# A change to a kernel

A Trainium2 kernel in raw Bass. Each change is traced through the code before it is run; then its result is given, and at the end why.

## The inputs

The reference program's inputs, by name, type and shape:

~~~text
L0_attn_x: float32 [4, 1024, 128]
L0_attn_in_proj_w: float32 [2, 512, 128]
L0_attn_conv_w: float32 [2, 256, 4]
L0_attn_conv_b: float32 [2, 256]
L0_attn_x_proj_w: float32 [2, 40, 256]
L0_attn_dt_proj_w: float32 [2, 256, 8]
L0_attn_dt_proj_b: float32 [2, 256]
L0_attn_A_log: float32 [2, 256, 16]
L0_attn_D: float32 [2, 256]
L0_attn_out_proj_w: float32 [2, 128, 256]
L0_ffn_Wq: float32 [16, 128, 64]
L0_ffn_Wk: float32 [16, 128, 64]
L0_ffn_Wv: float32 [16, 8, 128, 64]
L0_ffn_Wo: float32 [16, 8, 64, 128]
L0_ffn_Wsel_v: float32 [16, 8, 128]
L0_ffn_Wsel_o: float32 [16, 8, 128]
L0_ffn_ln1_g: float32 [128]
L0_ffn_ln1_b: float32 [128]
L0_ffn_ln2_g: float32 [128]
L0_ffn_ln2_b: float32 [128]
L0_ffn_W1: float32 [128, 512]
L0_ffn_b1: float32 [512]
L0_ffn_W2: float32 [512, 128]
L0_ffn_b2: float32 [128]
L1_attn_Wqkv: float32 [384, 128]
L1_attn_Wo: float32 [128, 128]
L1_attn_log_xi: float32 [16]
L1_attn_pi_gate_logit: float32 [16]
L1_attn_e_gate_logit: float32 [16]
L1_ffn_ln1_g: float32 [128]
L1_ffn_ln1_b: float32 [128]
L1_ffn_ln2_g: float32 [128]
L1_ffn_ln2_b: float32 [128]
L1_ffn_wq: float32 [128, 128]
L1_ffn_bq: float32 [128]
L1_ffn_wk: float32 [128, 128]
L1_ffn_bk: float32 [128]
L1_ffn_wv: float32 [128, 128]
L1_ffn_bv: float32 [128]
L1_ffn_wo: float32 [128, 128]
L1_ffn_bo: float32 [128]
L1_ffn_gate_w: float32 [128, 8]
L1_ffn_gate_b: float32 [8]
L1_ffn_w1: float32 [8, 128, 512]
L1_ffn_b1: float32 [8, 512]
L1_ffn_w2: float32 [8, 512, 128]
L1_ffn_b2: float32 [8, 128]
~~~

## The kernel

This version passes the check below. Parts that the changes do not touch are left out, as marked.

~~~python
import numpy as np
import concourse.bass as bass
from concourse import mybir
from contextlib import ExitStack
F32 = mybir.dt.float32
BF16 = mybir.dt.bfloat16
ALU = mybir.AluOpType
ACT = mybir.ActivationFunctionType
AX = mybir.AxisListType
NB = 4
L = 1024
NT = 8
D = 128
EPS = 1e-5
class Tally:
    def __init__(self, steps):
        self.at, seen = {}, {}
# ... lines 18 to 34 left out
    def empty(self, e, step):
        if self.turn[step] > 1:
            e.wait_ge(self.read[self.q[step]], self.turn[step] - 1)
    def filled(self, e, step):
        e.wait_ge(self.full[self.q[step]], self.turn[step])
    def taken(self, e, step):
        e.wait_ge(self.read[self.q[step]], self.turn[step])
    def fill(self, step):
        return self.full[self.q[step]], 1
    def take(self, step):
        return self.read[self.q[step]], 1
# ... lines 46 to 49 left out
        self.q, self.place, self.before, self.reader, self.turn = {}, {}, {}, {}, {}
        at, count, seen = 0, {"v": 0, "s": 0}, [{"v": 0, "s": 0} for _ in range(n)]
        for k, (step, width, reader) in enumerate(uses):
# ... lines 53 to 63 left out
    def empty(self, e, step):
        for reader, count in self.before[step].items():
            if count:
                e.wait_ge(self.read[reader], count)
    def filled(self, e, step):
        e.wait_ge(self.full, self.place[step])
    def taken(self, e, step):
        e.wait_ge(self.read[self.reader[step]], self.turn[step])
    def fill(self, step):
        return self.full, 1
    def take(self, step):
        return self.read[self.reader[step]], 1
# ... lines 76 to 78 left out
    def up(self):
        self.n += 1
        return self.sem, 1
    def wait(self):
        self.e.wait_ge(self.sem, self.n)
class Common:
    def __init__(self, nc, ctx):
# ... lines 86 to 88 left out
        self.ps = ctx.enter_context(nc.psum_tensor("ps", [128, 4096], F32))
        self.ident = sb("ident", [128, 128])
        self.identb = sb("identb", [128, 128], BF16)
        self.st = sb("ln_stats", [128, NT, 6])
        self.mv = sb("ln_mean_var", [128, NT, 2])
        self.rs = sb("ln_small", [128, 8, NT])
        self.X = sb("X", [128, NB * NT, D])
# ... lines 96 to 99 left out
        self.var_done, self.root_done = sem("var_done"), sem("root_done")
        self.norms = {}
        self.phase_done = sem("phase_done")
        self.own_v, self.own_a, self.own_g = sem("own_v"), sem("own_a"), sem("own_g")
        self.stored = sem("stored")
        self.own_count = self.own_count_a = 0
    def batch(self, b):
        return self.X[:, b * NT:(b + 1) * NT, :]
# ... lines 108 to 111 left out
def flat(t):
    return t.rearrange("p a d -> p (a d)")
# ... lines 114 to 117 left out
def row_stats(c, v, own, src, norm):
    S = c.rs
    for i in range(NT):
        v.bn_stats(c.st[:, i, :], src[:, i, :]).then_inc(*own.up())
    own.wait()
    for i in range(NT):
        v.bn_aggr(c.mv[:, i, :], c.st[:, i, :]).then_inc(*own.up())
    own.wait()
    v.tensor_scalar(S[:, 0, :], c.mv[:, :, 1], EPS, None, ALU.add, ALU.bypass).then_inc(c.var_done, 1)
    v.wait_ge(c.root_done, norm)
    v.reciprocal(S[:, 2, :], S[:, 1, :]).then_inc(*own.up())
    own.wait()
    v.tensor_tensor(S[:, 3, :], S[:, 2, :], S[:, 2, :], ALU.mult).then_inc(*own.up())
    own.wait()
    v.tensor_tensor(S[:, 4, :], S[:, 3, :], S[:, 0, :], ALU.mult).then_inc(*own.up())
    own.wait()
    v.tensor_scalar(S[:, 5, :], S[:, 4, :], -0.5, 1.5, ALU.mult, ALU.add).then_inc(*own.up())
# ... lines 135 to 143 stand in the diff
                              ALU.subtract, ALU.mult)
        if i == NT - 1:
            ins.then_inc(*(done or own.up()))
class Mamba:
# ... lines 148 to 150 left out
    def __init__(self, nc, ctx, room, c, W):
        self.c, self.W = c, W
        sb = lambda name, shape, dt=F32: room.enter_context(nc.sbuf_tensor("m_" + name, shape, dt))
# ... lines 154 to 159 left out
        self.mv, self.rs = sb("mv", [128, NB * NT, 2]), sb("rs", [128, 8, NB * NT])
        self.XN = sb("XN", [128, NT, 128])
# ... lines 162 to 195 left out
        at = {}
# ... lines 197 to 199 left out
        at[5], at[6] = [("dt", n, 1)], [("dt_t", n, 1), ("ln", n, 1)]
        at[8], at[9] = [("soft", n, 1)], [("soft_t", n, 1)]
        at[17] = [("gate", n, 0)]
# ... lines 203 to 251 left out
        for step, slot in self.first():
# ... lines 253 to 279 left out
        for step in (("gate", N - 1, 1), ("post", N - 1), ("post_t", N - 1)):
# ... lines 281 to 300 left out
    def stats(self, v, own, b0, b1, count):
        c, at = self.c, slice(b0 * NT, b1 * NT)
        S = self.rs[:, :, at]
        for b in range(b0, b1):
            v.wait_ge(c.x_in[b], 16)
            own.wait()
            for i in range(NT):
                v.bn_stats(c.st[:, i, :], c.batch(b)[:, i, :]).then_inc(*own.up())
            own.wait()
            for i in range(NT):
                v.bn_aggr(self.mv[:, b * NT + i, :], c.st[:, i, :]).then_inc(*own.up())
        own.wait()
        v.tensor_scalar(S[:, 0, :], self.mv[:, at, 1], EPS, None, ALU.add, ALU.bypass).then_inc(c.var_done, count)
        v.wait_ge(c.root_done, 1 if b0 == 0 else NB)
        v.reciprocal(S[:, 2, :], S[:, 1, :]).then_inc(*own.up())
# ... lines 316 to 329 left out
        for dst, src in ((self.w_cb[:, :, :], W["m_cb"]), (self.w_c[:, :, :, :], W["m_c"]),
                         (self.w_dt[0:32, :, :], W["m_dt"]),
                         (self.w_db[:, :, :], W["m_db"]), (self.w_a[:, :, :, :], W["m_a"]),
                         (self.w_d[:, :, :], W["m_d"]), (self.w_o[:, :, :, :], W["m_o"])):
            sp.dma_start(dst, src).then_inc(self.weights_in, 16)
        for step in self.steps:
# ... lines 336 to 363 left out
        for step in self.steps:
# ... lines 365 to 452 left out
    def scalar(self, s):
        c, r = self.c, self.r
        own = Own(s, c.own_a)
        s.wait_ge(c.ident_in, 16)
        s.activation(c.identb[:, :], c.ident[:, :], ACT.Copy).then_inc(c.identb_done, 1)
        for step in self.steps:
# ... lines 459 to 522 left out
            elif kind == "dt_t":
# ... lines 524 to 529 left out
                s.activation(self.R[h][:, :], ps, ACT.Relu, bias=self.w_db[:, l, h:h + 1]).then_inc(*r.take(fill))
# ... lines 531 to 536 left out
            elif kind == "soft_t":
                h, fill = step[2], ("soft", n, step[2])
                r.filled(s, fill)
                if n > 0:
                    kept, in_psum, _ = self.last_units(n - 1, h)
# ... lines 542 to 563 left out
    def vector(self, v):
        c, r = self.c, self.r
        own = Own(v, c.own_v)
        for step in self.steps:
# ... lines 568 to 599 left out
            elif kind == "soft_t":
# ... lines 601 to 603 left out
                if n > 0:
                    kept, _, by_pool = self.last_units(n - 1, h)
# ... lines 606 to 626 left out
            elif kind == "post_t" and self.items[n][1] == 1:
                Xb, fill = flat(c.batch(self.items[n][0])), ("post", n)
                r.filled(v, fill)
                v.tensor_tensor(Xb, Xb, r.ap(fill), ALU.add).then_inc(*r.take(fill))
# ... lines 631 to 640 left out
        for step in self.steps:
# ... lines 642 to 657 left out
def interleave(main, side, per=None):
    owed = 0.0
    for says in main:
        owed += says if per is None else per
        while owed >= 1:
            owed -= 1
            if next(side, StopIteration) is StopIteration:
                owed = -1e9
    for _ in side:
        pass
# ... lines 668 to 695 stand in the diff
    if n < 3 or 8 <= n < 11:
        for hh in range(2):
            at = 64 * hh + base
            e.dma_start(k[at:at + 3, :, :].bitcast(F32), W["n_ones"]).then_inc(done, 16)
    if n < 8:
        for side, dst in enumerate((q, k)):
            for hh in range(2):
                src = c.pieces[side, g].rearrange("(p c k) n -> c k p n", c=2, k=12)
                e.dma_start(dst[64 * hh + 48:64 * hh + 60, :, :], src[hh]).then_inc(done, 16)
    e.wait_ge(c.parts_out, 32 * (s + 1))
    for i, (qa, ka) in enumerate(PRODUCTS):
        for part, dst in ((qa, q), (3 + ka, k)):
            src = c.parts[s % 2, 64 * g:64 * g + 64, part, :].rearrange("(p c r) n -> c r p n", c=2, r=8)
            for hh in range(2):
                at = 64 * hh + 8 * i
                e.dma_start(dst[at:at + 8, :, :], src[hh]).then_inc(done, 16)
class SwitchHead:
    NORMS = 4
    def __init__(self, nc, ctx, room, c, W):
# ... lines 715 to 721 left out
        c.parts = nc.dram_tensor("n_parts", (2, 128, 6, L), BF16, kind="Internal").ap()
        c.pieces = nc.dram_tensor("n_pieces", (2, 2, 96, L), BF16, kind="Internal").ap()
# ... lines 724 to 729 left out
        self.lnp, self.b1 = sb("lnp", [128, 5, 128]), sb("b1", [128, 4])
# ... lines 731 to 739 left out
        self.XN = sb("XN", [128, NT, 128])
        self.OUTT, self.TA = [sb(f"OUTT{u}", [128, L]) for u in range(2)], sb("TA", [128, 2, L])
# ... lines 742 to 747 left out
        self.TT, self.TG = sb("TT", [128, 512]), sb("TG", [128, 3, 512])
# ... lines 749 to 751 left out
        self.P = [self.TMP[:, u * 1024:(u + 1) * 1024] for u in range(4)]
        dram = lambda name, shape, dt: nc.dram_tensor(name, shape, dt, kind="Internal").ap()
# ... lines 754 to 759 stand in the diff
        self.RG = self.TT[:, 0:512]
        tile = lambda u: flat(c.Y[:, u * NT:(u + 1) * NT, :])
        self.Y0, self.Y1, self.RT = tile(0), tile(1), self.TG[:, 0:2, :].rearrange("p a n -> p (a n)")
# ... lines 763 to 767 left out
        ring = ("rows", "gate", "gate_t", "qk", "v", "row", "max_t", "col", "sums", "bcast", "f_t", "f_rows",
                "f_up", "f_down", "d_rows", "d_qk", "d_qk2", "d_v")
        self.r = Ring(nc, ctx, "s_psum", [PS[:, u * 1024:(u + 1) * 1024] for u in range(3)],
                      [s for s in self.steps if s[0] in ring])
        norms = [s for s in self.steps if s[0] in ("norm", "f_ln1", "f_ln2", "d_norm")]
        self.norm = {s: self.NORMS + i + 1 for i, s in enumerate(norms)}
        for name in ("consts_in", "selg_in", "selg_done", "zeroed", "ln_chain", "ln_out", "top_v", "own_top", "b2_done", "spill_out", "top_done", "gt_hi",
                     "gt_mid", "gt_res", "gt_lo", "gates_out", "gv_out", "raw_done", "swap_in", "turn_done",
                     "rope_done", "wq_in", "wv_in", "gvj_in", "v_done", "mm_done", "m_s", "m_v", "m_in", "values_done",
                     "add_done", "o_done", "recip_done", "ot_done", "gs_in", "wo_in", "onto_done", "outt_done", "wf_in", "xn_in", "aff_done",
                     "t_in", "t_s", "t_v", "ij_in", "d_f", "d_hi", "d_mid", "d_lo", "d_res"):
            self.__setattr__(name, ctx.enter_context(nc.semaphore("s_" + name)))
    def order(self):
        out = []
        self.out = out
        out.extend([("weights_q", 0, 0), ("weights_v", 0, 0)])
        self.due, rows, vs = [], self.rows(), chain(*(self.v(k) for k in range(1, 8 * NB)))
        for _ in self.norm_pieces("norm", 0):
            pass
        out.extend([("consts", 0), ("rows", 0), ("gate", 0, 0)])
        self.qk(0, 0)
        out.extend([("top_a", 0, 0, 0), ("top_b", 0, 0, 0)])
        self.qk(0, 1)
        out.extend([("top_c", 0, 0, 0), ("top_d", 0, 0, 0), ("gv_store", 0), ("gates_of", 0, 0),
                    ("gates_first", 0)])
        for _ in range(16):
            next(rows)
        out.extend(self.due)
        self.due.clear()
        for t, _ in enumerate(self.v(0)):
            if t % 4 == 0:
                self.qk(1, t // 4)
# ... lines 800 to 805 stand in the diff
                ahead = chain(self.prelude(b + 1) if b + 1 < NB else self.tables(), self.ffn(b - 1) if b > 0 else iter(()),
                              self.decay() if b + 1 == NB else iter(()))
            if m % 64 == 56:
                for _ in ahead:
                    pass
            if m < 8:
                self.turn(m, rows, vs, first)
# ... lines 813 to 821 stand in the diff
    def turn(self, m, rows, vs, ahead):
        out, (b, j), d = self.out, self.pair(m // 8), m % 8
        part = lambda late: ((m - late) // 4, (m - late) % 4)
        due = lambda late: 0 <= (m - late) // 4 < 16 * NB
        if b < NB:
# ... lines 827 to 830 left out
            out.extend(("col", b, j, i // 8, i % 8) for i in (2 * d, 2 * d + 1))
            next(rows, None)
            next(rows, None)
# ... lines 834 to 866 left out
        for kind in ("gate_t", "gate_mid", "gate_res"):
# ... lines 868 to 921 left out
        for step in (("load",), ("em",), ("slope", 0), ("slope", 1), ("angle",), ("turns", 0), ("rest", 0), ("clamp", 0),
                     ("turns", 1), ("rest", 1), ("clamp", 1), ("sine",), ("sign",), ("stripe", 0), ("stripe", 1)):
            self.out.append(("t_" + step[0], NB - 1, *step[1:]))
            yield
    def decay(self):
# ... lines 927 to 930 left out
        for side in range(2):
            out.extend([("d_qk", 0, side), ("d_qk2", 0, side)])
            yield
# ... lines 934 to 940 stand in the diff
        for kind in ("f_load", "f_t"):
            out.append((kind, b))
            yield
        yield from self.norm_pieces("f_ln1", b)
        out.append(("f_aff", b))
        yield
        out.append(("f_rows", b, 0))
        yield
        for q in range(4):
            out.append(("f_up", b, q))
            if q < 3:
                out.append(("f_rows", b, q + 1))
            yield
            out.append(("f_down", b, q))
            yield
        out.append(("f_b2", b))
        yield
# ... lines 958 to 963 stand in the diff
        return 8 * b + j
    def sync(self, sp):
        c, W, r, n = self.c, self.W, self.r, self.n
        for dst, src in ((self.CS[:, :, :], W["s_cs"]), (self.WT[:, :], W["s_wt"]),
                         (self.wsel[:, :], W["s_sel"]), (self.b1[:, :], W["s_b1"]),
                         (self.lnp[:, :, :], W["s_lnp"].partition_broadcast(128))):
            sp.dma_start(dst, src).then_inc(self.consts_in, 16)
        sp.dma_start(self.M1[:, 0:16], W["s_selg"]).then_inc(self.selg_in, 16)
        sp.wait_ge(self.zeroed, 7)
        for step in self.steps:
            kind, b = step[0], step[1]
            if kind == "spill":
                sp.wait_ge(self.ln_out, self.ln(("norm", b)))
# ... lines 977 to 1040 left out
            elif kind == "f_load":
# ... lines 1042 to 1046 left out
                elif b > 0:
                    sp.wait_ge(self.aff_done, 2 * b)
# ... lines 1049 to 1056 left out
            elif kind == "t_load":
                sp.wait_ge(self.own_top, self.tops_v(NB - 1, 1, 2, 4))
                for dst, src in ((c.small[:, 0:3], W["d_row"]), (self.RT, W["c_pos"].partition_broadcast(128)),
# ... lines 1060 to 1062 left out
                    sp.dma_start(dst, src).then_inc(self.t_in, 16)
# ... lines 1064 to 1082 left out
    def ln(self, step):
        return self.norm[step] - self.NORMS
# ... lines 1085 to 1090 left out
    def half(self, b, j, q):
# ... lines 1092 to 1098 left out
    def tensor(self, pe):
        c, r, n = self.c, self.r, self.n
        for step in self.steps:
# ... lines 1102 to 1108 left out
            elif kind == "rows":
                pe.wait_ge(self.ln_out, self.ln(("norm", b)))
# ... lines 1111 to 1158 left out
            elif kind == "max_t":
                pe.wait_ge(self.mm_done, self.turns(b, j) + 1)
                r.empty(pe, step)
                pe.transpose(ps[0:16, 0:128], self.MM[:, :], c.ident[:, :]).then_inc(*r.fill(step))
# ... lines 1163 to 1194 left out
            elif kind == "bcast":
# ... lines 1196 to 1198 left out
                for i in range(2):
                    rows = slice(64 * i, 64 * i + 48)
# ... lines 1201 to 1203 left out
            elif kind == "onto":
# ... lines 1205 to 1207 left out
                if e == 0:
                    pe.wait_ge(self.outt_done, self.half(b, j, q))
                for i in range(2):
                    ins = pe.matmul(self.Z, self.WO[j % 2][:, 2 * e + i, :], self.OG[e % 2][:, i, :],
# ... lines 1212 to 1225 stand in the diff
                ins.then_inc(*r.fill(step))
            elif kind == "f_up":
                pe.wait_ge(self.wf_in, 32 * (b + 1))
                r.taken(pe, ("f_rows", b, j))
# ... lines 1230 to 1233 left out
                ins.then_inc(*r.fill(step))
            elif kind == "f_down":
                r.taken(pe, ("f_up", b, j))
# ... lines 1237 to 1243 stand in the diff
                pe.wait_ge(self.ln_out, self.ln(("d_norm", 0)))
                r.empty(pe, step)
                for i in range(NT):
                    ins = pe.transpose(ps[:, i * 128:(i + 1) * 128], self.XN[:, i, :], c.ident[:, :])
# ... lines 1248 to 1256 left out
            elif kind == "d_v":
# ... lines 1258 to 1262 left out
    def scalar(self, s):
        c, r, n = self.c, self.r, self.n
        for step in self.steps:
            kind, b = step[0], step[1]
# ... lines 1267 to 1283 stand in the diff
            elif kind == "consts":
                s.wait_ge(self.selg_in, 16)
# ... lines 1286 to 1343 left out
            elif kind == "sums":
                k = self.half(*step[1:])
                r.filled(s, step)
                s.activation(self.OR[k % 2][:, 1, :], ps[:, 0:512], ACT.Copy).then_inc(*r.take(step))
            elif kind == "f_rows":
                r.filled(s, step)
                if j == 0 and b + 2 < NB:
                    s.wait_ge(self.gt_res, 2 * (b + 3))
# ... lines 1352 to 1361 stand in the diff
                s.wait_ge(self.t_in, 16 * 6)
                dr = self.dr
# ... lines 1364 to 1390 left out
    def vector(self, v):
        c, r, n = self.c, self.r, self.n
        own = Own(v, c.own_v)
        own.n = c.own_count
        groups = lambda t: t.rearrange("p (g e) -> p g e", e=8)
        for step in self.steps:
            kind, b = step[0], step[1]
            j = step[2] if len(step) > 2 else None
            ps = r.ap(step) if step in r.q else None
            if kind in ("norm", "f_ln1", "f_ln2", "d_norm"):
# ... lines 1401 to 1421 stand in the diff
                if kind == "top_a":
                    r.taken(v, ("gate", b, j))
                if (b, j, t, x) != (0, 1, 0, 0):
                    v.wait_ge(self.own_top, self.tops_v(b, j, t, x))
                src, dst = (SG, T1, T2, T3)[x], (T1, T1, T3, T3)[x]
                v.tensor_reduce(self.M1[:, :], groups(src), AX.X, ALU.max).then_inc(*own.up())
                own.wait()
                v.tensor_tensor(groups(dst), groups(src), bcast(self.M1[:, :], 8), ALU.is_equal).then_inc(self.top_v, 1)
            elif kind in ("top_a", "top_b", "top_c", "top_d"):
                SG = self.f
# ... lines 1432 to 1436 left out
                src, T = (SG, T1) if kind in ("top_a", "top_b") else (T2, T3)
                if kind in ("top_a", "top_c"):
                    own.wait()
                    v.tensor_reduce(M1, groups(src), AX.X, ALU.max).then_inc(*own.up())
                    own.wait()
                    v.tensor_tensor(groups(T), groups(src), bcast(M1, 8), ALU.is_equal).then_inc(*own.up())
                    own.wait()
                    v.tensor_tensor(groups(T), groups(T), wt, ALU.mult).then_inc(*own.up())
                else:
                    own.wait()
                    v.tensor_reduce(M1, groups(T), AX.X, ALU.max).then_inc(*own.up())
# ... lines 1448 to 1450 left out
                if kind == "top_b":
                    v.scalar_tensor_tensor(T2, T1, -2.0, SG, ALU.mult, ALU.add).then_inc(*own.up())
                elif kind == "top_d":
                    v.tensor_tensor(T1, T1, T3, ALU.add).then_inc(*own.up())
# ... lines 1455 to 1480 left out
            elif kind == "v":
# ... lines 1482 to 1493 left out
                v.tensor_reduce(self.V[u][:, :, t, :], four(self.VP), AX.X, ALU.add).then_inc(self.v_done, 1)
# ... lines 1495 to 1517 left out
            elif kind == "recip":
                q, x, k = step[3], step[4], self.half(*step[1:4])
                part = self.OR[k % 2][:, 1, 128 * x:128 * x + 128]
                r.taken(v, ("sums", b, j, q))
                v.reciprocal(part, part).then_inc(self.recip_done, 1)
# ... lines 1523 to 1531 left out
            elif kind == "collect":
                q, k = step[3], self.half(*step[1:])
                half = self.OUTT[b % 2][:, 512 * q:512 * q + 512]
                v.wait_ge(self.onto_done, 4 * (k + 1))
                if j == 0:
                    if b > 1:
                        r.filled(v, ("f_t", b - 2))
                    v.tensor_copy(half, self.Z).then_inc(self.outt_done, 1)
                else:
                    v.wait_ge(self.outt_done, k - 1)
                    v.tensor_tensor(half, half, self.Z, ALU.add).then_inc(self.outt_done, 1)
# ... lines 1543 to 1549 stand in the diff
                v.tensor_tensor(y, y, ps[:, 0:256], ALU.add).then_inc(*r.take(step))
            elif kind in ("t_slope", "t_angle", "t_turns", "t_rest", "t_clamp", "t_sign", "t_stripe"):
                self.table(v, own, kind, j)
# ... lines 1553 to 1571 left out
    def table(self, v, own, kind, x):
# ... lines 1573 to 1580 left out
        if kind == "t_slope" and x == 0:
            v.wait_ge(self.t_s, 1)
            v.reciprocal(D2(4), D2(2)).then_inc(*own.up())
# ... lines 1584 to 1586 left out
            v.tensor_scalar(D2(2), D2(5), float(np.sqrt(8.0)), None, ALU.mult, ALU.bypass).then_inc(*own.up())
# ... lines 1588 to 1597 left out
        elif kind == "t_slope":
            own.wait()
            for side in range(2):
                o, q = D2(5 + side), 4 * side
                v.tensor_scalar(o, hb[:, 0, :], dr[:, 7, q:q + 1], dr[:, 7, q + 3:q + 4], ALU.mult,
                                ALU.add).then_inc(*own.up())
                own.wait()
                for i in (1, 2):
                    v.scalar_tensor_tensor(o, hb[:, i, :], dr[:, 7, q + i:q + i + 1], o, ALU.mult,
                                           ALU.add).then_inc(*own.up())
# ... lines 1608 to 1611 left out
        elif kind == "t_turns":
            own.wait()
            v.tensor_scalar(N, R, float(1.0 / tau), quarter[x], ALU.mult, ALU.add).then_inc(*own.up())
            own.wait()
            v.tensor_scalar(N, N, magic, None, ALU.add, ALU.bypass).then_inc(*own.up())
            own.wait()
            v.tensor_scalar(N, N, magic, None, ALU.subtract, ALU.bypass).then_inc(*own.up())
        elif kind == "t_rest":
            G = self.CSN[x]
            for src, k in ((R, c1), (G, c2), (G, c3)):
                own.wait()
                v.scalar_tensor_tensor(G, N, -k, src, ALU.mult, ALU.add).then_inc(*own.up())
        elif kind == "t_clamp":
            G = self.CSN[x]
            own.wait()
            v.tensor_scalar(G, G, float(quarter[x] * tau), top, ALU.add, ALU.min).then_inc(*own.up())
            own.wait()
            v.tensor_scalar(G, G, -top, None, ALU.max, ALU.bypass).then_inc(self.t_v, 1)
        elif kind == "t_sign":
            v.wait_ge(self.t_s, 3)
            v.tensor_scalar(self.CSN[1], self.CSN[1], small[:, 2:3], None, ALU.mult, ALU.bypass).then_inc(self.t_v, 1)
        elif kind == "t_stripe":
            v.wait_ge(self.ij_in, 32)
            v.wait_ge(self.t_v, 3 + 2 * x)
# ... lines 1636 to 1656 stand in the diff
        kind, b, j, t = step
        x, done, own = "abcd".index(kind[-1]), self.own_top, self.own_p
        groups = lambda a: a.rearrange("p (g e) -> p g e", e=8)
        SG, T1, T2, T3 = self.top_tiles(t)
        g.wait_ge(self.top_v, self.tops_v(b, j, t, x + 1))
        if kind in ("top_a", "top_c"):
            T = T1 if kind == "top_a" else T3
            g.tensor_tensor(groups(T), groups(T), self.WT[:, :].unsqueeze(1).to_broadcast([128, 64, 8]),
                            ALU.mult).then_inc(done, 1)
        elif kind == "top_b":
            g.tensor_tensor(T2, SG, T1, ALU.subtract).then_inc(*own.up())
            own.wait()
            g.tensor_tensor(T2, T2, T1, ALU.subtract).then_inc(done, 1)
        else:
            g.tensor_tensor(T1, T1, T3, ALU.add).then_inc(*own.up())
            own.wait()
            g.tensor_tensor(SG, SG, T1, ALU.mult).then_inc(done, 1)
            if b == 0:
                return
            g.wait_ge(done, self.tops_v(b, j, t, 4))
# ... lines 1677 to 1684 left out
    def gpsimd(self, g):
# ... lines 1686 to 1696 left out
        for step in self.steps:
# ... lines 1698 to 1701 left out
            elif step[0] == "qk":
# ... lines 1703 to 1710 left out
                g.tensor_tensor(self.QF[p % 3][:, step[3], :], self.TA[:, 0, :], self.TA[:, 1, :],
                                ALU.add).then_inc(self.rope_done, 1)
            elif step[0] == "d_qk2":
                self.r.taken(g, ("d_qk", *step[1:]))
                self.r.taken(g, step)
                g.tensor_tensor(self.RT, self.RT, self.Y0, ALU.add).then_inc(self.d_f, 1)
# ... lines 1717 to 1732 left out
            elif step[0] == "col" and step[4] > 0:
# ... lines 1734 to 1736 left out
                if t == 1:
                    if k > 1:
                        self.r.filled(g, ("sums", *self.pair((k - 2) // 2), k % 2))
                    g.tensor_tensor(PA, self.P[0], P, ALU.add).then_inc(self.add_done, 1)
                else:
                    g.wait_ge(self.add_done, 7 * k + t - 1)
                    g.tensor_tensor(PA, PA, P, ALU.add).then_inc(self.add_done, 1)
class NarrowAttentions:
    S, N = 2 * NB, 4 * NB
    LEAD = 12
    def __init__(self, nc, ctx, room, c, W):
# ... lines 1748 to 1755 left out
        self.XN, self.ON = sb("XN", [128, NT, 128]), sb("ON", [128, NT, 128])
# ... lines 1757 to 1762 left out
        self.lnp, self.bqk = sb("lnp", [128, 4, 128]), sb("bqk", [128, 2])
        self.glnp = sb("glnp", [128, 2, 128])
        self.parts, self.parts_out = c.parts, c.parts_out
        self.steps = self.order()
        self.n = Tally(self.steps)
        self.norm = {}
        for s in self.steps:
            if s[0] in ("norm", "norm2", "g_norm"):
                self.norm[s] = 17 + len(self.norm) + 1
        self.OB = [c.ps[:, 3072:3584], c.ps[:, 3584:4096]]
        engine = {"rows": "s", "g_rows": "s", "qk2": "v", "v": "v", "row": "v", "max_t": "s", "col": "s", "finish": "v",
                  "out_t": "s", "out": "v"}
        who = lambda s: ("v" if s[1] < NB else "s") if s[0] == "qk" else engine[s[0]]
        self.r = Banks(nc, ctx, "n_psum", c.ps, 6, [(s, 2, who(s)) for s in self.steps if s[0] in engine or s[0] == "qk"])
        self.last_col = {s[1]: s for s in self.steps if s[0] == "col"}
        self.last_row = {s[1]: s for s in self.steps if s[0] == "row"}
# ... lines 1779 to 1819 left out
        for kind in ("g_norm", "g_rows"):
# ... lines 1821 to 1832 left out
    def order(self):
# ... lines 1834 to 1841 left out
        for _ in side:
# ... lines 1843 to 1846 left out
        for n in range(self.N):
# ... lines 1848 to 1853 left out
            gone, done = 0, []
# ... lines 1855 to 1876 left out
        for _ in stream:
# ... lines 1878 to 1898 left out
    def sync(self, sp):
        W, r = self.W, self.r
        for step in self.steps:
# ... lines 1902 to 1914 left out
            elif kind == "consts":
                for dst, src in ((self.wf[:, :, :], W["f_w"]), (self.lnp[:, :, :], W["f_lnp"].partition_broadcast(128)),
                                 (self.bqk[:, :], W["f_bqk"]), (self.glnp[:, :, :], W["g_lnp"].partition_broadcast(128))):
                    sp.dma_start(dst, src).then_inc(self.consts_in, 16)
            elif kind == "max_t":
                sp.wait_ge(self.m_s, 3 * (n + 1))
                for i in range(3):
                    for hh in range(2):
                        row = 64 * hh + self.base(n) + i
# ... lines 1924 to 1927 left out
    def tensor(self, pe):
        c, r = self.c, self.r
        for step in self.steps:
# ... lines 1931 to 1938 left out
            elif kind == "g_rows":
                pe.wait_ge(self.norm_done, self.S)
# ... lines 1941 to 1988 left out
    def row(self, pe, step, ps):
# ... lines 1990 to 2047 left out
        for step in self.steps:
# ... lines 2049 to 2110 left out
    def vector(self, v):
        c, r, n_ = self.c, self.r, self.n
        own = Own(v, c.own_v)
        own.n = c.own_count
# ... lines 2115 to 2119 left out
        for step in self.steps:
# ... lines 2121 to 2158 left out
            elif kind == "max_mm":
# ... lines 2160 to 2162 left out
                half = lambda q: self.MX[:, q, :, :, :].rearrange("p c h t -> p (c h t)")
# ... lines 2164 to 2170 left out
            elif kind == "finish":
# ... lines 2172 to 2174 left out
                rs = self.RS[:, :].rearrange("p (c t h) -> p c t h", c=2, t=4)
# ... lines 2176 to 2195 left out
    def layer_norm(self, v, own, step):
# ... lines 2197 to 2204 left out
        Yb = c.Y[:, 0:NT, :] if first else c.Y[:, (n - NB) * NT:(n - NB + 1) * NT, :]
# ... lines 2206 to 2222 left out
        v.tensor_tensor(self.XN[:, :, :], self.XN[:, :, :], gain(0), ALU.mult).then_inc(*own.up())
        own.wait()
        v.tensor_tensor(self.XN[:, :, :], self.XN[:, :, :], gain(1), ALU.add).then_inc(self.norm_done, 1)
# ... lines 2226 to 2236 left out
    def gpsimd(self, g):
# ... lines 2238 to 2243 left out
        for step in self.steps:
            kind, n = step[0], step[1]
            if kind == "qk2":
                r.taken(g, ("qk", n, step[2]))
                r.taken(g, step)
                g.tensor_tensor(self.F, self.F, self.R, ALU.add).then_inc(self.f_done, 1)
# ... lines 2250 to 2256 left out
class MoeFfn:
# ... lines 2258 to 2260 left out
        self.lnp, self.gw, self.gb, self.WT = sb("lnp", [128, 2, 128]), sb("gw", [128, 8]), sb("gb", [128, 8]), sb("wt", [128, 8])
        self.w1, self.b1 = sb("w1", [128, 8, 512]), sb("b1", [128, 8, 4])
        self.w2, self.b2 = sb("w2", [128, 8, 4, 128]), sb("b2", [8, 128])
        self.HF = [sb(f"HF{v}", [128, 4, L]) for v in range(2)]
        self.XN, self.YM = sb("XN", [128, NT, 128]), sb("YM", [128, NT, 128])
# ... lines 2266 to 2285 left out
        for kind in ("norm", "rows") * (b > 0) + ("gate", ("oh_t", "bias")):
# ... lines 2287 to 2302 left out
    def sync(self, sp):
        W = self.W
        sp.dma_start(self.w1[:, 0, :], W["g_w1"][:, 0, :]).then_inc(self.w1_in, 16)
        for dst, src in ((self.lnp[:, :, :], W["g_lnp"].partition_broadcast(128)), (self.gw[:, :], W["g_w"]),
                         (self.gb[:, :], W["g_b"].partition_broadcast(128)), (self.WT[:, :], W["s_wt"]),
                         (self.b1[:, :, :], W["g_b1"]), (self.b2[:, :], W["g_b2"])):
            sp.dma_start(dst, src).then_inc(self.consts_in, 16)
# ... lines 2310 to 2315 left out
        for k, (_, b, _, t0, t1) in enumerate(self.lasts):
            sp.wait_ge(self.summed, k + 1)
            sp.dma_start(self.c.out[b].rearrange("(a p) d -> p a d", p=128)[:, t0:t1, :],
                         self.c.batch(b)[:, t0:t1, :]).then_inc(self.c.stored, 16)
        sp.wait_ge(self.c.stored, 16 * len(self.lasts))
    def tensor(self, pe):
        c, r = self.c, self.r
        for step in self.steps:
# ... lines 2324 to 2363 left out
            elif kind == "down":
# ... lines 2365 to 2369 left out
                for i, t in enumerate(tiles):
                    for m in range(4):
                        ins = pe.matmul(ps[:, i * 128:(i + 1) * 128], self.HF[e % 2][:, m, t * 128:(t + 1) * 128],
                                        self.w2[:, e, m, :], start=m == 0, stop=m == 3)
                ins.then_inc(*r.fill(step))
    def scalar(self, s):
        c, r = self.c, self.r
        s.wait_ge(self.consts_in, 96)
        own = Own(s, c.own_a)
        own.n = c.own_count_a
        for step in self.steps:
            kind, b = step[0], step[1]
            ps = r.ap(step) if step in r.q else None
            if kind == "norm":
                row_root(c, s, 28 + b + 1)
            elif kind == "rows":
                r.filled(s, step)
                if b > 1:
                    r.filled(s, ("up", b - 2, 7, 3))
                s.activation(self.HT[b % 2], ps, ACT.Copy).then_inc(*r.take(step))
# ... lines 2390 to 2394 left out
            elif kind == "up":
# ... lines 2396 to 2399 left out
                s.activation(self.HF[e % 2][:, m, :], ps, ACT.Relu, bias=self.b1[:, e, m:m + 1]).then_inc(*r.take(step))
    def vector(self, v):
        c, r = self.c, self.r
        own = Own(v, c.own_v)
        own.n = c.own_count
        v.wait_ge(self.consts_in, 96)
        gain = lambda i: self.lnp[:, i, :].unsqueeze(1).to_broadcast([128, NT, 128])
        for step in self.steps:
            kind, b = step[0], step[1]
            ps = r.ap(step) if step in r.q else None
            u = b % 2
            Yb = c.Y[:, b * NT:(b + 1) * NT, :]
            if kind == "norm":
                row_stats(c, v, own, Yb, 28 + b + 1)
                if b > 1:
                    r.filled(v, ("rows", b - 1))
                normalize(c, v, own, Yb, self.XN)
                own.wait()
                v.tensor_tensor(self.XN[:, :, :], self.XN[:, :, :], gain(0), ALU.mult).then_inc(*own.up())
                own.wait()
                v.tensor_tensor(self.XN[:, :, :], self.XN[:, :, :], gain(1), ALU.add).then_inc(self.norm_done, 1)
            elif kind == "gate":
                LG, T1, M1 = self.LG[:, :, :], self.T1[:, :, :], self.M1[:, :]
                r.filled(v, step)
                v.tensor_tensor(LG, ps[:, 0:64].rearrange("p (t e) -> p t e", e=8),
                                self.gb[:, :].unsqueeze(1).to_broadcast([128, NT, 8]), ALU.add).then_inc(*r.take(step))
                r.taken(v, step)
                v.tensor_reduce(M1, LG, AX.X, ALU.max).then_inc(*own.up())
# ... lines 2428 to 2430 left out
                v.tensor_tensor(T1, T1, self.WT[:, :].unsqueeze(1).to_broadcast([128, NT, 8]), ALU.mult).then_inc(*own.up())
                own.wait()
                v.tensor_reduce(M1, T1, AX.X, ALU.max).then_inc(*own.up())
                own.wait()
                v.tensor_tensor(self.OH[u][:, :, :], T1, bcast(M1, 8), ALU.is_equal).then_inc(self.oh_done, 1)
            elif kind == "bias":
                r.filled(v, step)
                v.tensor_tensor(flat(self.ACC[u][:, :, :]), flat(Yb), ps, ALU.add).then_inc(*r.take(step))
            elif kind == "down":
# ... lines 2440 to 2452 left out
                v.tensor_tensor(dst, dst, ym, ALU.add).then_inc(self.summed if e == 7 else self.acc_done, 1)
            elif kind == "sum":
                v.wait_ge(self.acc_done, 7 * (b + 1))
                v.tensor_tensor(flat(c.batch(b)), flat(c.batch(b)), flat(self.ACC[u][:, :, :]), ALU.add).then_inc(*own.up())
# ... lines 2457 to 2466 left out
def program(nc, W, out):
    with ExitStack() as ctx:
# ... lines 2469 to 2476 left out
        def _(sp):
            sp.dma_start(c.ident[:, :], W["c_ident"]).then_inc(c.ident_in, 16)
            for b in range(NB):
                sp.dma_start(c.batch(b), W["x"][b].rearrange("(a p) d -> p a d", p=128)).then_inc(c.x_in[b], 16)
# ... lines 2481 to 2484 left out
        def _(s):
# ... lines 2486 to 2489 left out
        def _(v):
# ... lines 2491 to 2494 left out
        def _(g):
# ... lines 2496 to 2499 left out
        def _(pe):
# ... lines 2501 to 2503 left out
def lay_out(i):
    a = {n: np.asarray(v) for n, v in i.items()}
    w = {"x": a["L0_attn_x"]}
    half = lambda v: np.moveaxis(v.reshape(2, 2, 128, *v.shape[2:]), 2, 0)
# ... lines 2508 to 2525 left out
def extra_layout(w, a):
# ... lines 2527 to 2530 left out
    half = 16
# ... lines 2532 to 2555 left out
    rows = np.zeros((128, 3), np.float32)
# ... lines 2557 to 2603 left out
~~~

## The check

Each version is built for the chip and then run in the instruction-level simulator with its race detector on. The run must end, and the outputs must be finite and agree with the reference within bounds. A version can fail by a data race, a semaphore race, a deadlock, NaN or inf, wrong values, a read of memory that it has not written, or a refusal by the build. The simulator fills memory that was never written with NaN and refuses most reads of bytes that still belong to an earlier tile.

## Change 1, to the kernel above

~~~diff
--- before.py
+++ after.py
@@ -135,9 +135,9 @@
     own.wait()
     v.tensor_tensor(S[:, 6, :], S[:, 5, :], S[:, 2, :], ALU.mult).then_inc(*own.up())
     own.wait()
-def row_root(c, s, norm):
+def row_root(c, s, norm, at=slice(0, NT)):
     s.wait_ge(c.var_done, norm)
-    s.activation(c.rs[:, 1, :], c.rs[:, 0, :], ACT.Sqrt).then_inc(c.root_done, 1)
+    s.activation(c.rs[:, 1, at], c.rs[:, 0, at], ACT.Sqrt).then_inc(c.root_done, 1)
 def normalize(c, v, own, src, dst, done=None):
     for i in range(NT):
         ins = v.tensor_scalar(dst[:, i, :], src[:, i, :], c.mv[:, i, 0:1], c.rs[:, 6, i:i + 1],
@@ -668,28 +668,28 @@
 def chain(*gs):
     for g in gs:
         yield from g
-def stats_sums(c, v, own, src, norm):
-    for i in range(NT):
+def stats_sums(c, v, own, src, norm, at=slice(0, NT)):
+    for i in range(at.start, at.stop):
         v.bn_stats(c.st[:, i, :], src[:, i, :]).then_inc(*own.up())
     own.wait()
-    for i in range(NT):
+    for i in range(at.start, at.stop):
         v.bn_aggr(c.mv[:, i, :], c.st[:, i, :]).then_inc(*own.up())
     own.wait()
-    v.tensor_scalar(c.rs[:, 0, :], c.mv[:, :, 1], EPS, None, ALU.add, ALU.bypass).then_inc(c.var_done, 1)
-def stats_scale(c, v, own, norm, done):
-    S = c.rs
+    v.tensor_scalar(c.rs[:, 0, at], c.mv[:, at, 1], EPS, None, ALU.add, ALU.bypass).then_inc(c.var_done, 1)
+def stats_scale(c, v, own, norm, done, at=slice(0, NT)):
+    S = lambda i: c.rs[:, i, at]
     v.wait_ge(c.root_done, norm)
-    v.reciprocal(S[:, 2, :], S[:, 1, :]).then_inc(*own.up())
+    v.reciprocal(S(2), S(1)).then_inc(*own.up())
     own.wait()
-    v.tensor_tensor(S[:, 3, :], S[:, 2, :], S[:, 2, :], ALU.mult).then_inc(*own.up())
+    v.tensor_tensor(S(3), S(2), S(2), ALU.mult).then_inc(*own.up())
     own.wait()
-    v.tensor_tensor(S[:, 4, :], S[:, 3, :], S[:, 0, :], ALU.mult).then_inc(*own.up())
+    v.tensor_tensor(S(4), S(3), S(0), ALU.mult).then_inc(*own.up())
     own.wait()
-    v.tensor_scalar(S[:, 5, :], S[:, 4, :], -0.5, 1.5, ALU.mult, ALU.add).then_inc(*own.up())
+    v.tensor_scalar(S(5), S(4), -0.5, 1.5, ALU.mult, ALU.add).then_inc(*own.up())
     own.wait()
-    v.tensor_tensor(S[:, 6, :], S[:, 5, :], S[:, 2, :], ALU.mult).then_inc(*own.up())
+    v.tensor_tensor(S(6), S(5), S(2), ALU.mult).then_inc(*own.up())
     own.wait()
-    v.scalar_tensor_tensor(S[:, 7, :], c.mv[:, :, 0], -1.0, S[:, 6, :], ALU.mult, ALU.mult).then_inc(*done)
+    v.scalar_tensor_tensor(S(7), c.mv[:, at, 0], -1.0, S(6), ALU.mult, ALU.mult).then_inc(*done)
 PRODUCTS = [(0, 0), (0, 1), (1, 0), (1, 1), (0, 2), (2, 0)]
 def unit_rows(e, c, W, n, q, k, base, done):
     s, g = n // 2, n % 2
@@ -754,6 +754,7 @@
         self.xn_d, self.gv_d = dram("s_xn", (3, 128, L), F32), dram("s_gv", (2, 128, 8, 128), F32)
         self.gt_d = dram("s_gt", (2, 3, 128, L), BF16)
         self.HF = self.GV[:, :, :, :].rearrange("p j t e -> p (j t e)").rearrange("p (f n) -> p f n", f=4)
+        self.HF2 = self.TG[:, 0:2, :].rearrange("p a (f n) -> p (a f) n", n=256)
         WF = self.GT[:, :, :].rearrange("p a n -> p (a n)").bitcast(F32)
         self.WF1, self.WF2 = WF[:, 0:512], WF[:, 512:1024].rearrange("p (f n) -> p f n", f=4)
         self.f = flat(self.XN[:, :, :])
@@ -800,6 +801,7 @@
         for _ in range(self.LEAD):
             next(rows)
         first = self.gates_first()
+        last = self.last_ffn()
         for m in range(64 * NB + self.BCAST + 1):
             b = m // 64
             if b < NB and m % 64 == 0:
@@ -813,9 +815,10 @@
                 next(first, None)
             else:
                 self.turn(m, rows, vs, ahead)
-        for i, _ in enumerate(self.ffn(NB - 1)):
-            if i == 0:
-                out.append(("d_load", 0))
+            if m >= 64 * NB + self.BCAST - 4:
+                next(last)
+        for _ in last:
+            pass
         return out
     LEAD = 4
     SUMS, BCAST = 5, 9
@@ -934,7 +937,7 @@
             for kind in ("d_hi", "d_mid", "d_lo"):
                 out.append((kind, 0, side))
                 yield
-        out.append(("d_v", 0))
+        out.extend([("d_v", 0), ("f_load", NB - 1)])
         yield
     def ffn(self, b):
         out = self.out
@@ -958,6 +961,20 @@
         yield from self.norm_pieces("f_ln2", b)
         out.append(("f_end", b))
         yield
+    def last_ffn(self):
+        out, b = self.out, NB - 1
+        norm = lambda kind, p: [(kind + x, b, p) for x in ("", "_root", "_scale", "_out")]
+        rows_up = lambda q: [("f_rows", b, q), ("f_up", b, q)]
+        for piece in ([("f_t", b, 0)], norm("f_ln1", 0)[:2], norm("f_ln1", 0)[2:], [("f_aff", b, 0)],
+                      [("f_t", b, 1), ("d_load", 0)]):
+            out.extend(piece)
+            yield
+        out.extend(rows_up(0) + norm("f_ln1", 1)[:2] + rows_up(1) + norm("f_ln1", 1)[2:])
+        out.extend([("f_down", b, 0), ("f_aff", b, 1), ("f_down", b, 1)] + rows_up(2) + [("f_b2", b, 0)] + rows_up(3))
+        out.extend(norm("f_ln2", 0)[:2] + [("f_down", b, 2), ("f_down", b, 3)] + norm("f_ln2", 0)[2:] + [("f_b2", b, 1)])
+        out.extend(norm("f_ln2", 1)[:2] + [("f_end", b, 0)] + norm("f_ln2", 1)[2:] + [("f_end", b, 1)])
+    def part(self, step):
+        return slice(4 * step[2], 4 * step[2] + 4) if len(step) > 2 else slice(0, NT)
     def xt(self, b):
         return self.c.XTB[:, b % 2 * L:(b % 2 + 1) * L]
     def turns(self, b, j):
@@ -1212,14 +1229,15 @@
                                     start=e == i == 0, stop=e == 3 and i == 1)
                 ins.then_inc(self.onto_done, 1)
             elif kind == "f_t":
-                pe.wait_ge(self.outt_done, 16 * (b + 1))
-                r.empty(pe, step)
-                for t in range(NT):
-                    ins = pe.transpose(ps[:, t * 128:(t + 1) * 128], self.OUTT[b % 2][:, t * 128:(t + 1) * 128],
-                                       c.ident[:, :])
+                at = self.part(step)
+                pe.wait_ge(self.outt_done, 16 * (b + 1) - (at.stop < NT))
+                r.empty(pe, step)
+                for t in range(at.stop - at.start):
+                    x = (at.start + t) * 128
+                    ins = pe.transpose(ps[:, t * 128:(t + 1) * 128], self.OUTT[b % 2][:, x:x + 128], c.ident[:, :])
                 ins.then_inc(*r.fill(step))
             elif kind == "f_rows":
-                pe.wait_ge(self.aff_done, 2 * b + 1)
+                pe.wait_ge(self.aff_done, 2 * b + 1 + (b == NB - 1 and j > 1))
                 r.empty(pe, step)
                 for t in range(2):
                     ins = pe.transpose(ps[:, t * 128:(t + 1) * 128], self.XN[:, 2 * j + t, :], c.ident[:, :])
@@ -1237,7 +1255,7 @@
                 r.empty(pe, step)
                 for t in range(2):
                     for m in range(4):
-                        ins = pe.matmul(ps[:, t * 128:(t + 1) * 128], self.HF[:, m, t * 128:(t + 1) * 128],
+                        ins = pe.matmul(ps[:, t * 128:(t + 1) * 128], self.hidden(b, j)[:, m, t * 128:(t + 1) * 128],
                                         self.WF2[:, m, :], start=m == 0, stop=m == 3)
                 ins.then_inc(*r.fill(step))
             elif kind == "d_rows":
@@ -1267,17 +1285,17 @@
             j = step[2] if len(step) > 2 else None
             ps = r.ap(step) if step in r.q else None
             if kind in ("norm_root", "f_ln1_root", "f_ln2_root", "d_norm_root"):
-                row_root(c, s, self.norm[kind[:-5], b])
+                row_root(c, s, self.norm[kind[:-5], *step[1:]], self.part(step))
             elif kind in ("norm_out", "f_ln1_out", "f_ln2_out", "d_norm_out"):
                 src = c.batch(b) if kind in ("norm_out", "d_norm_out") else self.XN
                 if kind == "d_norm_out":
                     s.wait_ge(self.aff_done, 2 * (NB - 1))
-                s.wait_ge(self.ln_chain, self.ln((kind[:-4], b)))
+                s.wait_ge(self.ln_chain, self.ln((kind[:-4], *step[1:])))
                 if kind == "norm_out" and b > 0:
                     r.filled(s, ("gate_t", b - 1, 1))
                     if b > 2:
                         s.wait_ge(self.aff_done, 2 * (b - 2))
-                for i in range(NT):
+                for i in range(self.part(step).start, self.part(step).stop):
                     ins = s.activation(self.XN[:, i, :], src[:, i, :], ACT.Identity, scale=c.rs[:, 6, i:i + 1],
                                        bias=c.rs[:, 7, i:i + 1])
                 ins.then_inc(self.ln_out, 1)
@@ -1352,10 +1370,12 @@
                 s.activation(self.TT[:, j % 2 * 256:(j % 2 + 1) * 256], ps[:, 0:256], ACT.Copy).then_inc(*r.take(step))
             elif kind == "f_up":
                 r.filled(s, step)
-                if j > 0:
+                if b < NB - 1 and j > 0:
                     r.filled(s, ("f_down", b, j - 1))
+                elif j > 1:
+                    r.filled(s, ("f_down", b, j - 2))
                 for m in range(4):
-                    ins = s.activation(self.HF[:, m, :], ps[:, m * 256:(m + 1) * 256], ACT.Relu,
+                    ins = s.activation(self.hidden(b, j)[:, m, :], ps[:, m * 256:(m + 1) * 256], ACT.Relu,
                                        bias=self.b1[:, m:m + 1])
                 ins.then_inc(*r.take(step))
             elif kind == "t_em":
@@ -1401,21 +1421,21 @@
                 if kind == "d_norm":
                     v.wait_ge(self.aff_done, 2)
                 elif kind == "f_ln1":
-                    r.taken(v, ("f_t", b))
+                    r.taken(v, ("f_t", *step[1:]))
                 elif kind == "f_ln2":
-                    v.wait_ge(self.b2_done, b + 1)
+                    v.wait_ge(self.b2_done, b + 1 + (j or 0))
                 if self.ln(step) > 1:
                     v.wait_ge(self.ln_out, self.ln(step) - 1)
                 stats_sums(c, v, own, c.batch(b) if kind in ("norm", "d_norm") else self.XN,
-                           self.norm[step])
+                           self.norm[step], self.part(step))
             elif kind in ("norm_scale", "f_ln1_scale", "f_ln2_scale", "d_norm_scale"):
-                stats_scale(c, v, own, self.norm[kind[:-6], b], (self.ln_chain, 1))
+                stats_scale(c, v, own, self.norm[kind[:-6], *step[1:]], (self.ln_chain, 1), self.part(step))
             elif kind == "consts":
                 v.wait_ge(self.consts_in, 16 * 5)
                 v.wait_ge(self.selg_done, 1)
                 v.wait_ge(self.zeroed, 7)
             elif kind in ("f_b2", "f_aff", "f_end") and b == NB - 1:
-                self.affine(v, own, kind, b)
+                self.affine(v, own, *step)
             elif kind in ("top_a", "top_b", "top_c", "top_d") and self.narrow(b, j):
                 t, x = step[3], "abcd".index(kind[-1])
                 SG, T1, T2, T3 = self.top_tiles(t)
@@ -1543,7 +1563,8 @@
             elif kind == "f_t":
                 v.wait_ge(self.xn_in, 16 * (b + 1))
                 r.filled(v, step)
-                v.tensor_tensor(self.f, self.f, ps, ALU.add).then_inc(*r.take(step))
+                half = self.f[:, 128 * self.part(step).start:128 * self.part(step).stop]
+                v.tensor_tensor(half, half, ps[:, 0:half.shape[1]], ALU.add).then_inc(*r.take(step))
             elif kind == "f_down":
                 y = flat(self.XN[:, 2 * j:2 * j + 2, :])
                 r.filled(v, step)
@@ -1636,21 +1657,25 @@
             for g in range(2):
                 v.tensor_scalar(self.stripe(x, g), (self.Y0, self.RT)[x][0:96, :], dr[:, 5 + x, g:g + 1], None, ALU.mult,
                                 ALU.bypass).then_inc(self.t_v, 1)
-    def affine(self, e, own, kind, b):
-        X, row = self.XN[:, :, :], lambda i: self.lnp[:, i, :].unsqueeze(1).to_broadcast([128, NT, 128])
+    def affine(self, e, own, kind, b, *p):
+        at = self.part((kind, b, *p))
+        X, row = self.XN[:, at, :], lambda i: self.lnp[:, i, :].unsqueeze(1).to_broadcast([128, at.stop - at.start, 128])
         if kind == "f_b2":
-            for q in (2, 3):
+            for q in (at.stop // 2 - 2, at.stop // 2 - 1):
                 self.r.taken(e, ("f_down", b, q))
             e.tensor_tensor(X, X, row(4), ALU.add).then_inc(self.b2_done, 1)
             return
-        e.wait_ge(self.ln_out, self.ln(("f_ln1" if kind == "f_aff" else "f_ln2", b)))
+        e.wait_ge(self.ln_out, self.ln(("f_ln1" if kind == "f_aff" else "f_ln2", b, *p)))
         g = 0 if kind == "f_aff" else 2
         e.tensor_tensor(X, X, row(g), ALU.mult).then_inc(*own.up())
         own.wait()
         e.tensor_tensor(X, X, row(g + 1), ALU.add).then_inc(*((self.aff_done, 1) if kind == "f_aff" else own.up()))
         if kind == "f_end":
             own.wait()
-            e.tensor_tensor(flat(self.c.batch(b)), flat(self.c.batch(b)), self.f, ALU.add).then_inc(self.aff_done, 1)
+            rows = self.c.batch(b)[:, at, :]
+            e.tensor_tensor(rows, rows, X, ALU.add).then_inc(self.aff_done, 1)
+    def hidden(self, b, q):
+        return self.HF2 if b == NB - 1 and q % 2 else self.HF
     def top_tiles(self, t):
         return self.f[:, t * 256:t * 256 + 512], *(self.TG[:, u, :] for u in range(3))
     def top(self, g, step):
~~~

### Trace

1. The hunks, in order.
- `row_root`, `stats_sums`, `stats_scale` take `at`, a slice of tiles in `c.rs`, `c.mv`, `c.st`.
- `HF2` is a [128, 4, 256] view of `TG[:, 0:2, :]`, the bytes of `RT`.
- `order`: the last FFN becomes the generator `last`, advanced in the final turns.
- `decay` now ends with `("f_load", 3)`.
- `last_ffn` splits f_t, f_ln1, f_aff, f_b2, f_ln2 and f_end of batch 3 into halves p = 0, 1; `part` gives tiles 0:4 or 4:8.
- PE: f_t half and `outt_done` target; f_rows `aff_done` target; f_down reads `hidden`.
- ACT: root and out steps by half; f_up waits and writes `hidden`.
- DVE: waits of f_ln1 and f_ln2, f_t add by half, `affine` by half.

2. Does `next(last)` run out? m runs 0 to 256 + 9 = 265; the test is m >= 261, so five calls. The first loop of `last_ffn` yields five times. The trailing `for _ in last` emits the rest. No `StopIteration`.

3. Keys. Whole steps have length 2, so `step[1:]` is `(b,)` and `self.norm[kind[:-5], *step[1:]]` equals the old key. Half steps `("f_ln1", 3, p)` enter `norms` through `s[0]`. `ln` numbers follow step order, where f_ln1 0, f_ln1 1, f_ln2 0, f_ln2 1 appear in sequence. `r.filled(v, ("f_t", b - 2))` asks b − 2 ≤ 1, still length 2. `affine` receives `*step`; the Pool call is left out, and a four-argument call still fits `*p`.

4. Is half 0 of `OUTT[1]` complete before `("f_t", 3, 0)`? The wait is 64 − 1 = 63 for tiles 0:4 and 64 for tiles 4:8. Collect k raises `outt_done` to k + 1. `half` is left out; the old constant 16(b + 1) and `pair((k - 2) // 2), k % 2` give k = 16b + 2j + q. The last q = 0 collect is k = 62, giving 63, and it writes columns 0:512, which f_t 0 reads. Does collect 62 precede m = 261? With `part(late)` = (m − late)//4 and late 9, half 62 covers m = 257 to 260 and half 63 covers 261 to 264. The lines placing onto and collect are left out; the shift of four turns matches f_t 1 at m = 265. No cycle is shown.

5. `aff_done` counts. Before batch 3 the count is 6. f_aff 0 gives 7, f_aff 1 gives 8, f_end 0 gives 9, f_end 1 gives 10. f_rows j = 0, 1 wait 7 and read tiles 0:4; j = 2, 3 wait 8 and read tiles 4:8. Both match. Waits at 2, 2(b − 2), 2b ≤ 6 and 2(NB − 1) = 6 are unchanged. The final count moves from 8 to 10; any later-phase wait on it is left out, so it cannot be judged. `b2_done`: f_ln2 0 waits 4, f_ln2 1 waits 5, supplied by f_b2 0 and f_b2 1.

6. f_load moved into `decay`. It writes `XN` (`self.f`, signalled by `xn_in`), which PE reads in d_rows. It follows `d_v` in the list; beside the printed `aff_done` wait, its waits for b = 3 stand in lines 1049 to 1056, left out. The `elif b > 0` ahead of them shows an earlier branch exists, but its content is not printed.

7. DVE chain on `XN`, tiles 0:4. f_t add, then f_ln1 0 waits `r.taken(v, ("f_t", 3, 0))`. ACT f_ln1_out 0 waits `ln_chain`. f_aff 0 waits `ln_out`. f_down 0 adds into tiles 0:2 after `r.filled`, which follows PE f_up 0, which follows `r.taken(pe, ("f_rows", 3, 0))`, so the transposes have read those tiles. f_b2 0 waits f_down 0 and 1 (4//2 − 2, 4//2 − 1); f_b2 1 waits 2 and 3. Each names the tiles it writes.

8. Shared `c.rs`, `c.st`, `c.mv`. Halves use disjoint columns. Reuse of columns 0:4 by f_ln2 0 waits `ln_out` ≥ ln − 1, which is f_ln1_out 1. The `own.wait()` after bn_stats covers the earlier multiply of f_aff 1 as well. f_ln2 1 waits f_ln2_out 0, which is listed before it. Every increment of `var_done`, `root_done`, `ln_chain` stays behind the previous wait of its chain.

9. Deadlock in the tail? Ring order: rows0, up0, rows1, up1, down0, down1, rows2, up2, rows3, up3, down2, down3, three slots. PE rows2 waits 8 from f_aff 1, which DVE reaches after f_down 0 and f_ln1_out 1, both earlier. PE down1 needs the slot of rows1, read early by ACT. up3 reuses the slot of rows2. down2 reuses the slot of up2, read by ACT after `filled(f_down 0)`. DVE f_ln2 0 precedes f_down 2 but needs only `b2_done` 4 and f_ln1_out 1. ACT f_ln2_root 0 follows up3, whose needs are all upstream. No cycle.

10. `HF` and `HF2` alternation. j = 0, 2 use `HF`; j = 1, 3 use `HF2`. For b = 3, j = 2 waits `filled(f_down 0)`, the reader of `HF`; j = 3 waits f_down 1, the reader of `HF2`. For b < 3, j > 0 takes the first branch. PE f_down j waits `r.taken(pe, ("f_up", b, j))`, raised on the last Relu. Shapes: (a f) = 2 × 2 = 4 rows of 256 fp32; the dtype of `HF` derives from `GV`, whose declaration is left out, while `WF2` is fp32, matching `HF2`.

11. First write of `HF2`, f_up 1, has no own wait on earlier users of `TG[:, 0:2]`. Those users include the top steps (early), `RT` in the tables, Pool's d_qk2 add `RT + Y0`, and DVE `t_stripe` with x = 1. The tables and `decay` belong to `ahead` of b = 3, drained at m = 248 by `m % 64 == 56`. DVE reads of `RT` come before f_aff 0 in the strict FIFO queue of VectorE, and f_up 1 follows `aff_done` 7 through PE rows1 and up1. Whether the last read itself is covered by a counted semaphore depends on the d_hi, d_mid, d_lo lines, left out; the `own.wait()` calls and `d_f` chain point to an order. No DMA out of `RT` is printed.

12. `TT` halves. ACT rows j writes half j % 2; rows2 overwrites half 0 after ACT f_up 0 waited on PE up0 filled, and rows3 after up1. Closed by `r.filled(s, step)` in f_up.

13. f_t on DVE: `half` is [128, 512], `ps[:, 0:512]` is one PSUM input over one bank filled by four transposes. f_end uses `rows` and `X`, both [128, 4, 128] fp32 in SBUF, with `own.wait()` before it. Legal.

14. Weighing. No printed line gives a fault: counts 63/64, 7/8, 4/5 agree, and the ring has no cycle. Open points rest on lines left out: the early f_load over `XN`, and earlier readers of `RT`. The riskiest new access is the Relu into `HF2`, closed against PE by `r.filled(s, ("f_down", b, j - 2))`. The forecast is a pass, with a data race as the next likeliest outcome.

Verdict before the run: it passes the check (chance of passing: 62 in 100).

### Result

The version failed with a data race.

~~~text
RaceCondition: Single-core race (core 0)
WRITE(ln_small) without proper synchronization with prior op READ(ln_small) which is Activation instruction #1532, but this WRITE is only synchronized with Activation instructions through #1531.
Prior Instruction I-7962 : ACT Activation wait:S[var_done]>=18 out=[dt.float32@ln_small_set+8:[[64, 128], [1, 8]]] in=[dt.float32@ln_small_set:[[64, 128], [1, 8]], 0, 1, 0] func=ActivationFunctionType.Sqrt  update:S[root_done]++1
Current Instruction I-18927 : DVE TensorScalarPtr wait:S[own_v]>=478 out=[dt.float32@ln_small_set:[[64, 128], [1, 8]]] in=[dt.float32@ln_mean_var_set+1:[[16, 128], [2, 8]], 0.00001] op0=AluOpType.add reverse0=False op1=AluOpType.bypass reverse1=False apply_transpose=False is_tensor_scalar_addr=False is_scalar_tensor_tensor=False is_tensor_tensor_scan=False negate_second_output=False  update:S[var_done]++1
~~~

## Trying a fix

The DVE write of `ln_small` row 0 is unordered after ACT's Sqrt, which reads that row behind `var_done` >= 18. Both access all 8 columns, while number 18 in `SwitchHead` is now a half norm of four. Formerly 4 + 13 norms ended at 17. `last_ffn` splits `f_ln1` and `f_ln2` of batch 3 in two, so 15 norms end at 19, yet `NarrowAttentions` still starts at `17 + len(self.norm) + 1` = 18. Likely its first Sqrt, called in a left-out line, is let through by the old `("f_ln2", 3, 0)` count, before the DVE writes its variances. A repair must number from 20. `MoeFfn` has the same slip at two places: `28 + b + 1` must become `30 + b + 1`. The shared counters are cumulative, so the later bases are the place.

~~~diff
--- before.py
+++ after.py
@@ -1794,5 +1794,5 @@
         for s in self.steps:
             if s[0] in ("norm", "norm2", "g_norm"):
-                self.norm[s] = 17 + len(self.norm) + 1
+                self.norm[s] = 19 + len(self.norm) + 1
         self.OB = [c.ps[:, 3072:3584], c.ps[:, 3584:4096]]
         engine = {"rows": "s", "g_rows": "s", "qk2": "v", "v": "v", "row": "v", "max_t": "s", "col": "s", "finish": "v",
@@ -2407,5 +2407,5 @@
             ps = r.ap(step) if step in r.q else None
             if kind == "norm":
-                row_root(c, s, 28 + b + 1)
+                row_root(c, s, 30 + b + 1)
             elif kind == "rows":
                 r.filled(s, step)
@@ -2436,5 +2436,5 @@
             Yb = c.Y[:, b * NT:(b + 1) * NT, :]
             if kind == "norm":
-                row_stats(c, v, own, Yb, 28 + b + 1)
+                row_stats(c, v, own, Yb, 30 + b + 1)
                 if b > 1:
                     r.filled(v, ("rows", b - 1))
~~~

With bases 19 and 30, each Sqrt of the later phases waits for the variances of its own norm, and each DVE reciprocal for its own root, which orders the next write of row 0. The halves inside `SwitchHead` keep their numbers. The risk is a left-out line with a literal count: of `var_done` or `root_done`, or of `aff_done`, which now ends at 10 instead of 8. The early `f_load` may also hide a fault. A pass is likelier than not. Chance of passing: 80 in 100.

The patched version passed the check.

The run confirms both bases together; no run tested the `MoeFfn` hunk alone, and the patched version was not run on a chip. The patch cures the fault and gives up neither the halves nor the early `f_load`. The try's "likely" rests on a left-out Sqrt call, but the message prints that Sqrt with a wait for 18 over all eight columns. In `SwitchHead` the Sqrt with number 18 covers only four, so the one reported belongs to the first norm of `NarrowAttentions`. The bases remain literals, so another split would break them again; a base computed from `NORMS` and the norm lists would not.

## Why change 1 failed

The deciding rule: on a counter that runs on across phases, a wait target must be high enough that earlier increments alone cannot reach it without the awaited one, and no higher than the counter can get while the waiter is held. Before the change, only the later phase's own variance write could lift the counter past 17, and that protected its Sqrt.

A chip would be harmed: the Trainium skill, "Trainium Architecture — The Big Picture", states that engines synchronize only through semaphores, so the root can come from the previous norm's variance.

The trace in hindsight. Step 3 noted that "Half steps `("f_ln1", 3, p)` enter `norms`" but never counted them. Step 8 then closed with "Every increment of `var_done`, `root_done`, `ln_chain` stays behind the previous wait of its chain", which was tested inside `SwitchHead` only and does not hold for the first norm of `NarrowAttentions`, whose Sqrt can run before its variances are written. Both `var_done` and `root_done` are counted across phases. No step visited the printed constants `17 + len(self.norm) + 1` and `28 + b + 1`, so step 14's "No printed line gives a fault" is false.

Step 5 asked about later phases for the wrong semaphore: `aff_done` is created by `SwitchHead` under the prefix `s_`. The open points of steps 6 and 11, the early `f_load` and the write into `HF2`, stand unchanged in the patched version, which passed the check.

To carry over. When a change adds, removes or splits steps that increment a semaphore shared across phases, recount its total at the end of the phase and compare it with every hard-coded base that later phases use in their waits.
